# A change to a kernel

A Trainium2 kernel in raw Bass. Each change is traced through the code before it is run; then its result is given, and at the end why.

## The inputs

From the reference program:

~~~python
kernel_name = 'mk_vit_tower_d1_tok_img256_r4_06f017'
~~~

The reference program's inputs, by name, type and shape:

~~~text
x: float32 [32, 3, 64, 64]
L0_tok_W: float32 [64, 768]
L0_tok_b: float32 [64]
L0_attn_ln_g: float32 [64]
L0_attn_ln_b: float32 [64]
L0_attn_w_qkv: float32 [64, 768]
L0_attn_w_out: float32 [256, 64]
L0_attn_b_out: float32 [64]
L0_attn_res_kernel: float32 [8, 1, 33, 1]
L0_ffn_Wg: float32 [64, 8]
L0_ffn_bg: float32 [8]
L0_ffn_W1: float32 [8, 64, 128]
L0_ffn_b1: float32 [8, 128]
L0_ffn_W2: float32 [8, 128, 64]
L0_ffn_b2: float32 [8, 64]
~~~

## The kernel

This version passes the check below. Parts that the changes do not touch are left out, as marked.

~~~python
from contextlib import ExitStack
import numpy as np
import concourse.bass as bass
from concourse import mybir
F32 = mybir.dt.float32
BF16 = mybir.dt.bfloat16
F16 = mybir.dt.float16
ALU = mybir.AluOpType
ACT = mybir.ActivationFunctionType
AX = mybir.AxisListType.X
IMAGES = 32
TOKENS = 16
PADS = 112
ROWS = TOKENS + 1
PER_TILE = 7
TILES = -(-IMAGES // PER_TILE)
D = 64
HEADS = 8
DH = 32
CHUNKS = 6
EXPERTS = 8
# ... lines 22 to 24 left out
BLOCKS = [min(PER_TILE, IMAGES - PER_TILE * t) for t in range(TILES)]
R = [ROWS * n for n in BLOCKS]
OFF = [ROWS * PER_TILE * t for t in range(TILES)]
RMAX = R[0]
ALL_ROWS = ROWS * IMAGES
C = HEADS * ROWS
WIDE = 128
S = 256.0
FAR = float(2.0 ** 100)
SHIFT = 7.0 / 4.0
UNITS = [11.0 / 8.0, -27.0 / 16.0, 51.0 / -64.0 + SHIFT * 27.0 / 8.0, -51.0 / 64.0, -51.0 / 64.0 - 4.0 * SHIFT]
# ... lines 36 to 38 left out
CST = dict(ident=128, blocks=RMAX, wcol=ROWS, wsym=ROWS, eye=ROWS, selw=PER_TILE,
           before=EXPERTS * EXPERTS, farl=RMAX, farr=RMAX)
def starts(widths):
    out, at = {}, 0
# ... lines 43 to 46 left out
def vit_layer(nc, x_in, p128_in, p65_in, p119_in, b2_in, cst_in, out):
    with ExitStack() as ctx:
        def sb(name, shape, dt=F32):
            return ctx.enter_context(nc.sbuf_tensor(name, shape, dt))
        def sem(name):
            return ctx.enter_context(nc.semaphore(name))
        x_sb = sb("x_sb", [128, CHUNKS * ALL_ROWS])
        col128, n128 = starts(P128)
        col65, n65 = starts(P65)
        col119, n119 = starts(P119)
        colc, nc_ = starts(CST)
        p128 = sb("p128", [128, n128])
        p65 = sb("p65", [128, n65])
        p119 = sb("p119", [RMAX, n119])
# ... lines 61 to 64 left out
        def v65(name, rows=D):
            return p65[0:rows, col65[name][0]:col65[name][1]]
        def v119(name):
            return p119[:, col119[name][0]:col119[name][1]]
        def const(name, rows=128):
            return cst[0:rows, colc[name][0]:colc[name][1]]
        tokw = v128("tokw").rearrange("p (c e) -> p c e", c=CHUNKS)
        wvT = v128("wvT").rearrange("p (c e) -> p c e", c=2)
        woutbd = v128("woutbd").rearrange("p (c n) -> p c n", c=2)
        w2 = v128("w2").rearrange("p (e d) -> p e d", e=EXPERTS)
        wqk = v65("wqk", 128).rearrange("p (c m) -> p c m", c=4)
        toep = v119("toep").rearrange("p (h c) -> p h c", h=HEADS)
        ident = const("ident")
# ... lines 78 to 82 left out
        moments = sb("moments", [RMAX, TILES, 2])
        powarg = sb("powarg", [RMAX, TILES, 2])
        rstd = sb("rstd", [RMAX, TILES, 2])
# ... lines 86 to 96 stand in the diff
        e = sb("e", [RMAX, 2, HEADS, ROWS])
        z = sb("z", [RMAX, 2, HEADS])
        rz = sb("rz", [RMAX, 2, HEADS])
# ... lines 100 to 106 left out
        bd = sb("bd", [RMAX, TILES, 2, HEADS, WIDE], F16)
        qbd = sb("qbd", [RMAX, TILES, 2, HEADS, WIDE], F16)
        aT16 = sb("aT16", [RMAX, TILES, 2, HEADS, ROWS], F16)
        a16 = sb("a16", [RMAX, TILES, 2, HEADS, ROWS], F16)
        x16 = sb("x16", [RMAX, TILES, 2, HEADS, ROWS], F16)
        q16 = sb("q16", [RMAX, TILES, 2, HEADS, ROWS], F16)
        times = sb("times", [128, 3, 128], F16)
        units = sb("units", [RMAX, len(UNITS), HEADS + 2, ROWS], F16)
        blocks16 = sb("blocks16", [RMAX, RMAX], F16)
        unit16 = sb("unit16", [RMAX, ROWS], F16)
        xm = sb("xm", [RMAX, TILES, HEADS, ROWS])
# ... lines 118 to 124 stand in the diff
        wlast = sb("wlast", [2 * D, PAIR])
        zT = sb("zT", [128, TILES, RMAX])
        gate = sb("gate", [RMAX, EXPERTS])
# ... lines 128 to 135 left out
        ffnT = sb("ffnT", [2 * D, 2, RMAX])
        attT = sb("attT", [2 * D, 2, RMAX])
        twice = sb("twice", [2 * D, D])
# ... lines 139 to 150 stand in the diff
        def B_ATT(t): return 2 + t % 2
        def B_FFN(t): return 3 if t == TILES - 1 else 0
        AT_TURNED = 128
        B_MISC, B_UP, B_PICK = 1, 4, 6
        x_in_sem = [sem(f"x_loaded{t}") for t in range(TILES)]
        tokw_loaded, wv_loaded, p65_loaded = sem("tokw_loaded"), sem("wv_loaded"), sem("p65_loaded")
        p119_loaded, cst_loaded, ffn_loaded = sem("p119_loaded"), sem("cst_loaded"), sem("ffn_loaded")
# ... lines 158 to 165 stand in the diff
        q_made, x_made = sem("q_made"), sem("x_made")
        mix_done, att_done, zt_done, gate_done = (sem(n) for n in ("mix_done", "att_done", "zt_done", "gate_done"))
        mix_half = sem("mix_half")
        up_done, pickT_done, pickb_done, ffn_done = (sem(n) for n in (
            "up_done", "pickT_done", "pickb_done", "ffn_done"))
        ffnT_done, ffnT_ready, attT_done, attT_ready = (sem(n) for n in (
            "ffnT_done", "ffnT_ready", "attT_done", "attT_ready"))
        dve_step = sem("dve_step")
        setup_done, choose_step, units_ready = sem("setup_done"), sem("choose_step"), sem("units_ready")
        times_ready, twice_ready, onehot_ready = sem("times_ready"), sem("twice_ready"), sem("onehot_ready")
        emb_read, arg_ready, xc_ready = sem("emb_read"), sem("arg_ready"), sem("xc_ready")
        k_ready, score_ready, score_read = sem("k_ready"), sem("score_ready"), sem("score_read")
        a_ready, abd_ready = sem("a_ready"), sem("abd_ready")
        peak_ready, peak1_ready = sem("peak_ready"), sem("peak1_ready")
        ah_ready = sem("ah_ready")
        abd_act_ready = sem("abd_act_ready")
        al_ready = sem("al_ready")
        xh_ready, xl_ready, xbd_ready, xbd_act_ready = (sem(n) for n in (
            "xh_ready", "xl_ready", "xbd_ready", "xbd_act_ready"))
        qh_ready, ql_ready, qbd_ready, qbd_act_ready = (sem(n) for n in (
            "qh_ready", "ql_ready", "qbd_ready", "qbd_act_ready"))
        scale_ready = sem("scale_ready")
        mix_ready, mixbd_ready, mixbd_act_ready = sem("mix_ready"), sem("mixbd_ready"), sem("mixbd_act_ready")
        h2_read, arg2_ready, zn_ready = sem("h2_read"), sem("arg2_ready"), sem("zn_ready")
        gate_read, pick_ready, pickT_ready, hidm_ready, res_ready = (sem(n) for n in (
            "gate_read", "pick_ready", "pickT_ready", "hidm_ready", "res_ready"))
        wvo_ready, xnT_ready, qk_ready, v_ready, e_ready = (sem(n) for n in (
            "wvo_ready", "xnT_ready", "qk_ready", "v_ready", "e_ready"))
        cols_ready, gram_read, at_ready = sem("cols_ready"), sem("gram_read"), sem("at_ready")
        zT_ready, hid_ready = sem("zT_ready"), sem("hid_ready")
        pool_setup, rstd_ready, rstd2_ready, base_ready, base_step = (sem(n) for n in (
            "pool_setup", "rstd_ready", "rstd2_ready", "base_ready", "base_step"))
        def x_tile(t, c):
            at = CHUNKS * OFF[t] + c * R[t]
# ... lines 200 to 202 left out
        def mask(t, heads=HEADS):
            m = const("blocks", R[t])[:, 0:R[t]].rearrange("p (g c) -> p g c", c=ROWS)
            return m[:, None, :, :].broadcast_to([R[t], heads, BLOCKS[t], ROWS])
        def spread(engine_tt, dst, src, t, n):
            r = slice(0, R[t])
            shape = [R[t], 2 * HEADS, n, ROWS]
            m = blocks16[r, 0:n * ROWS].rearrange("p (g c) -> p g c", c=ROWS)
            return engine_tt(
                dst[r, t, :, :, 0:n * ROWS].rearrange("p s h (g c) -> p (s h) g c", c=ROWS),
                src[r, t].rearrange("p s h c -> p (s h) c")[:, :, None, :].broadcast_to(shape),
                m[:, None, :, :].broadcast_to(shape), ALU.mult)
# ... lines 214 to 223 stand in the diff
                 ("zn", zn[:, :, :, D - 1:D], 1.0), ("wz", wz[D:, 0:EXPERTS], 0.0), ("wlast", wlast[:], 0.0),
                 ("qbd", qbd[:, 0:TILES - 1, :, :, RMAX:], 0.0), ("qbd", qbd[:, TILES - 1, :, :, R[-1]:], 0.0)]
        def filled(name):
            return max(n + 1 for n, fill in enumerate(fills) if fill[0] == name)
        @block.sync
        def _(sp):
            sp.dma_start(p128[:, 0:CHUNKS * D], p128_in[:, 0:CHUNKS * D]).then_inc(tokw_loaded, 16)
            for t in range(TILES):
                cols = slice(CHUNKS * OFF[t], CHUNKS * (OFF[t] + R[t]))
                sp.dma_start(x_sb[:, cols], x_in[:, cols]).then_inc(x_in_sem[t], 16)
            sp.dma_start(p119[:, D:], p119_in[:, D:]).then_inc(p119_loaded, 16)
            sp.dma_start(p128[:, col128["w2"][0]:], p128_in[:, col128["w2"][0]:]).then_inc(ffn_loaded, 16)
            first = slice(col65["wg"][0], col65["w1"][0] + EXPERTS // 2 * HIDDEN)
            second = slice(col65["w1"][0] + EXPERTS // 2 * HIDDEN, n65)
            for rows, cols, at in ((0, first, 0), (D, second, EXPERTS)):
                sp.dma_start(wz[rows:rows + D - 1, at:], p65_in[0:D - 1, cols]).then_inc(wz_loaded, 16)
                sp.dma_start(wz[rows + D - 1:rows + D, at:], p65_in[D:D + 1, cols]).then_inc(wz_loaded, 16)
            sp.wait_ge(pool_setup, filled("wlast"))
            for rows, cols, at in ((0, first, 0), (D, second, EXPERTS)):
                sp.dma_start(wlast[rows:rows + D - 1, at:], p65_in[D - 1:D, cols].broadcast_to(
                    [D - 1, cols.stop - cols.start])).then_inc(wz_loaded, 16)
            sp.wait_ge(pool_setup, filled("b2"))
            sp.dma_start(b2[0:EXPERTS, :], b2_in).then_inc(bias_loaded, 16)
            for t in range(TILES):
                sp.wait_ge(res_ready, t + 1)
                sp.dma_start(out[OFF[t]:OFF[t] + R[t], :], res[0:R[t], t, :]).then_inc(stored, 16)
            sp.wait_ge(stored, 16 * TILES)
        @block.gpsimd
        def _(pool):
            def fill(n):
                if n:
                    pool.wait_ge(pool_setup, n)
                nc.gpsimd.memset(fills[n][1], fills[n][2]).then_inc(pool_setup, 1)
# ... lines 257 to 264 left out
            def base_of(t):
                r = slice(0, R[t])
                if t == 0:
                    pool.wait_ge(p119_loaded, 16)
# ... lines 269 to 271 left out
                nc.gpsimd.tensor_tensor(base[r, t, :], h[r, t, :], v119("bout")[r, :],
                                        ALU.add).then_inc(base_step, 1)
                pool.wait_ge(base_step, 2 * t + 2)
                nc.gpsimd.tensor_tensor(base[r, t, :], base[r, t, :], h2[r, t, :],
                                        ALU.add).then_inc(base_ready, 1)
            pool.wait_ge(pool_setup, group_ends[0])
            rstd_of(0)
            for s in range(TILES + 1):
                if s + 1 < len(group_ends):
# ... lines 281 to 283 left out
                    pool.wait_ge(pool_setup, group_ends[s + 1])
# ... lines 285 to 288 left out
            pool.wait_ge(pool_setup, filled("wz"))
            pool.wait_ge(wz_loaded, 6 * 16)
            nc.gpsimd.tensor_tensor(wz[:, :], wz[:, :], wlast[:, :], ALU.subtract).then_inc(wz_ready, 1)
            for t in range(TILES):
                r = slice(0, R[t])
                pool.wait_ge(arg2_ready, t + 1)
                nc.gpsimd.tensor_tensor(rstd[r, t, 0:1], powarg[r, t, 0:1], exponent[r, 0:1],
                                        ALU.pow).then_inc(rstd2_ready, 1)
        @block.scalar
# ... lines 298 to 346 stand in the diff
                        scale=const("blocks", R[t])[:, ROWS * g:ROWS * g + 1])
                return last
            def spread_a(t):
# ... lines 350 to 367 stand in the diff
            for n, factor in enumerate(UNITS):
                nc.scalar.activation(units[:, n, 1:HEADS + 1], const("eye", RMAX)[:, None, :].broadcast_to([RMAX, HEADS, ROWS]),
                                     ACT.Copy, scale=factor * S / 7.5).then_inc(units_ready, 1)
            for n, factor in enumerate((S, -3.5 * S, -3.375 * S)):
                nc.scalar.activation(times[:, n, :], ident, ACT.Copy, scale=factor).then_inc(times_ready, 1)
            for half in range(2):
                rows = slice(D * half, D * half + D)
                nc.scalar.copy(twice[rows, :], ident[rows, rows]).then_inc(twice_ready, 1)
# ... lines 376 to 387 stand in the diff
                    softmax_exp(s - 1)
                if s >= 2:
                    columns_out(s - 2)
# ... lines 391 to 402 stand in the diff
            def first_x(t, count):
                r = slice(0, R[t])
                act.wait_ge(x_made, count)
                nc.scalar.activation(x16[r, t, 0], ps[r, B_ITER(t), AT_SQUARE:AT_SQUARE + C].rearrange("p (h c) -> p h c", c=ROWS),
# ... lines 407 to 413 stand in the diff
                nc.scalar.activation(q16[r, t, 0], ps[r, B_ITER(t), AT_SQUARE:AT_SQUARE + C].rearrange("p (h c) -> p h c", c=ROWS),
# ... lines 415 to 421 stand in the diff
                start_x(t)
                if t >= 1:
                    spread_x(t - 1, t)
# ... lines 425 to 437 left out
            def spread_mix(t):
                r = slice(0, R[t])
                act.wait_ge(mix_ready, t + 1)
                for g in range(BLOCKS[t] - MIX_ACT_BLOCKS[t], BLOCKS[t]):
                    last = nc.scalar.activation(mixbd[r, t, :, ROWS * g:ROWS * g + ROWS], mix[r, t], ACT.Copy,
                                                scale=const("blocks", R[t])[:, ROWS * g:ROWS * g + 1])
                last.then_inc(mixbd_act_ready, 1)
# ... lines 445 to 466 left out
            def pick_out(t):
# ... lines 468 to 471 left out
                src = bank(B_MISC, EXPERTS, R[t])
# ... lines 473 to 518 left out
        def _(dve):
            steps = [0]
            def own(instruction):
                steps[0] += 1
                instruction.then_inc(dve_step, 1)
                dve.wait_ge(dve_step, steps[0])
            tt, ts, stt = nc.vector.tensor_tensor, nc.vector.tensor_scalar, nc.vector.scalar_tensor_tensor
            def layernorm_stats(t, src):
                r = slice(0, R[t])
                own(nc.vector.bn_stats(stats[r, t, :], src))
                own(nc.vector.bn_aggr(moments[r, t, :], stats[r, t, :]))
# ... lines 530 to 536 stand in the diff
            def embed(t):
                r = slice(0, R[t])
                if t == 0:
                    dve.wait_ge(tokb_loaded, 16)
                dve.wait_ge(emb_done, t + 1)
                tt(h[r, t, :], bank(B_EMB, R[t], D), v119("tokb")[r, :], ALU.add).then_inc(emb_read, 1)
                dve.wait_ge(emb_read, t + 1)
                layernorm_stats(t, h[r, t, :])
                ts(powarg[r, t, 0:1], moments[r, t, 1:2], EPS, None, ALU.add).then_inc(arg_ready, 1)
                ts(powarg[r, t, 1:2], moments[r, t, 1:2], 1.0 + EPS, EPS * EPS, ALU.mult, ALU.add
                   ).then_inc(arg_ready, 1)
# ... lines 548 to 567 stand in the diff
            def softmax(t):
                r = slice(0, R[t])
                p = t % 2
                wcol = const("wcol", R[t])[:, None, :].broadcast_to([R[t], HEADS, ROWS])
                wsym = const("wsym", R[t])[:, None, :].broadcast_to([R[t], HEADS, ROWS])
                dve.wait_ge(e_ready, t + 1)
                own(tt(e[r, p], e[r, p], wcol, ALU.mult))
                own(nc.vector.tensor_reduce(z[r, p, :], e[r, p], AX, ALU.add))
                own(nc.vector.reciprocal(rz[r, p, :], z[r, p, :]))
                own(tt(e[r, p], e[r, p], rz[r, p, :, None].broadcast_to([R[t], HEADS, ROWS]), ALU.mult))
                tt(a[r, t], e[r, p], wsym, ALU.mult).then_inc(a_ready, 1)
                dve.wait_ge(a_ready, t + 1)
                nc.vector.tensor_copy(a16[r, t, 0], a[r, t]).then_inc(ah_ready, 1)
            def spread_a(t):
                r = slice(0, R[t])
                if t == 0:
                    dve.wait_ge(setup_done, 4)
# ... lines 585 to 591 stand in the diff
                pads = colw[0:rows, t0:t0 + n, :, 0:1].rearrange("p t h c -> p (t h) c")
                own(ts(pads, pads, PADS ** -0.5, None, ALU.mult))
                own(nc.vector.tensor_reduce(peaks[0:rows, t0:t0 + n],
                                            colw[0:rows, t0:t0 + n].rearrange("p t h c -> p t (h c)"),
                                            AX, ALU.max))
# ... lines 597 to 599 left out
            for s in range(TILES + 2):
# ... lines 601 to 608 left out
                if 1 <= s <= TILES:
                    if s == 1:
                        dve.wait_ge(pool_setup, filled("peaks"))
# ... lines 612 to 616 left out
            nc.vector.tensor_reduce(peak[:, :], peaks[:, :], AX, ALU.max).then_inc(peak_ready, 1)
            dve.wait_ge(peakT_done, 1)
            nc.vector.tensor_reduce(peak1[:, :], bank(B_PEAK, 1, PER_TILE), AX, ALU.max).then_inc(peak1_ready, 1)
            dve.wait_ge(peakb_done, 1)
            nc.vector.reciprocal(rscale[:, :], bank(B_PEAK, RMAX, 1)).then_inc(scale_ready, 1)
# ... lines 622 to 626 left out
            def second_x(t, count):
                r = slice(0, R[t])
                dve.wait_ge(xh_ready, count)
                stt(x16[r, t, 1], ps[r, B_ITER(t), AT_SQUARE:AT_SQUARE + C].rearrange("p (h c) -> p h c", c=ROWS), -0.25 / S,
                    x16[r, t, 0], ALU.mult, ALU.subtract).then_inc(xl_ready, 1)
            def spread_x(t, count):
                dve.wait_ge(xl_ready, count)
                spread(tt, bd, x16, t, BLOCKS[t] - ACT_BLOCKS[t]).then_inc(xbd_ready, 1)
            def second_q(t, count):
                r = slice(0, R[t])
                dve.wait_ge(qh_ready, count)
                stt(q16[r, t, 1], ps[r, B_ITER(t), AT_SQUARE:AT_SQUARE + C].rearrange("p (h c) -> p h c", c=ROWS), 1.0 / S,
                    q16[r, t, 0], ALU.mult, ALU.subtract).then_inc(ql_ready, 1)
            def spread_q(t, count):
                dve.wait_ge(ql_ready, count)
                spread(tt, qbd, q16, t, BLOCKS[t] - ACT_BLOCKS[t]).then_inc(qbd_ready, 1)
            dve.wait_ge(scale_ready, 1)
            dve.wait_ge(gram_read, TILES)
# ... lines 645 to 659 left out
                        spread_q(TILES - 1, it * TILES + TILES)
                    else:
                        spread_x(t - 1, it * TILES + (TILES + t))
            def mix_out(t):
                r = slice(0, R[t])
                if t == 0:
# ... lines 666 to 672 stand in the diff
                r, n = slice(0, R[t]), BLOCKS[t] - MIX_ACT_BLOCKS[t]
                shape = [R[t], HEADS, n, ROWS]
                dve.wait_ge(mix_ready, t + 1)
                m = const("blocks", R[t])[:, 0:n * ROWS].rearrange("p (g c) -> p g c", c=ROWS)
                tt(mixbd[r, t, :, 0:n * ROWS].rearrange("p h (g c) -> p h g c", c=ROWS),
                   mix[r, t][:, :, None, :].broadcast_to(shape), m[:, None, :, :].broadcast_to(shape), ALU.mult
# ... lines 679 to 780 left out
        def _(pe):
            mm = nc.tensor.matmul
            def parts_product(out, stationary, moving):
                steps = [(stationary[:, i], moving[:, j]) for i in range(stationary.shape[1])
                         for j in range(moving.shape[1])]
                for i, (lhsT, rhs) in enumerate(steps):
                    last = mm(out, lhsT, rhs, start=(i == 0), stop=(i == len(steps) - 1))
                return last
# ... lines 789 to 796 stand in the diff
                if t == 0:
                    pe.wait_ge(tokw_loaded, 16)
# ... lines 799 to 802 left out
                for c in range(CHUNKS):
                    last = mm(bank(B_EMB, R[t], D), x_tile(t, c), tokw[:, c, :],
                              start=(c == 0), stop=(c == CHUNKS - 1))
                last.then_inc(emb_done, 1)
            def turn(t):
# ... lines 808 to 854 stand in the diff
                if t >= 1:
                    pe.wait_ge(cols_ready, t)
                pe.wait_ge(emb_read, min(t + 4, TILES))
                mm(ps[0:BLOCKS[t], B_COLS, AT_COLS:AT_COLS + C], const("selw", R[t])[:, 0:BLOCKS[t]],
                   a[r, t].rearrange("p h c -> p (h c)"), start=True, stop=True).then_inc(cols_done, 1)
                if t == 0:
# ... lines 861 to 886 stand in the diff
                for _ in range(n):
                    mm(bank(b, 128, 3 * 128), times[:, 0, :], times[:, :, :].rearrange("p n c -> p (n c)"),
                       start=True, stop=True)
            def keep_clock_up(n):
                for _ in range(n):
                    mm(bank(B_IDLE, 128, 512), xnT[:, 0:128], xnT[:, 0:512], start=True, stop=True)
            pe.wait_ge(pool_setup, filled("xnT"))
# ... lines 894 to 896 left out
            for s in range(TILES + 2):
# ... lines 898 to 901 left out
                elif s + 1 < TILES:
# ... lines 903 to 906 left out
                    scores(s - 1)
                if s == 1:
# ... lines 909 to 928 stand in the diff
            def times_unit(t, n, parts):
                r = slice(0, R[t])
                for i in range(2):
                    mm(ps[:, B_ITER(t), AT_SQUARE:AT_SQUARE + C], times[r, n, :],
                       parts[r, t, i].rearrange("p h c -> p (h c)"), start=False, stop=False)
            def add_unit(t, n):
                r = slice(0, R[t])
                mm(ps[:, B_ITER(t), 0:C + 2 * ROWS], times[r, 0, :], units[r, n].rearrange("p h c -> p (h c)"),
# ... lines 937 to 939 left out
            def add_square(t, spread_parts, parts):
                r = slice(0, R[t])
                for k in range(HEADS):
                    real = AT_SQUARE + k * ROWS
                    for i in range(2):
                        for j in range(2):
                            out = beside(t, real, AT_SQUARE + C) if j == 0 else beside(t, 0, real)
                            last = mm(out, spread_parts[r, t, i, k, :], parts[r, t, :, k, :],
                                      start=False, stop=(k == HEADS - 1 and i + j == 2))
                return last
            def first_square(t, count, first):
# ... lines 951 to 957 left out
                pe.wait_ge(xbd_act_ready, count)
                add_square(t, bd, x16).then_inc(q_made, 1)
            def second_square(t, count, unit):
# ... lines 961 to 965 left out
                add_square(t, qbd, q16).then_inc(x_made, 1)
# ... lines 967 to 978 left out
            def mix_of(t):
                r = slice(0, R[t])
                pe.wait_ge(xbd_ready, TILES * ITERS + t + 1)
                pe.wait_ge(xbd_act_ready, TILES * ITERS + t + 1)
# ... lines 983 to 986 left out
                halves = ps[:, B_MIX(t), 0:2 * C].rearrange("p (s h c) -> p s h c", s=2, c=ROWS)
                for k in range(HEADS):
                    for i in range(2):
                        last = mm(halves[:, :, k, :], bd[r, t, i, k, :], aT16[r, t, :, k, :],
                                  start=(i == 0), stop=(i == 1))
                last.then_inc(mix_done, 1)
            for t in range(TILES - 1):
                second_square(t, TILES * (ITERS - 1) + t + 1, 4)
            mix_of(0)
            second_square(TILES - 1, TILES * ITERS, 4)
# ... lines 997 to 1002 stand in the diff
                pe.wait_ge(mixbd_act_ready, t + 1)
                if t >= 2:
# ... lines 1005 to 1012 stand in the diff
                if t == 0:
                    pe.wait_ge(twice_ready, 2)
                pe.wait_ge(attT_ready, t + 1)
                mm(ps[0:R[t], B_ATT(t), AT_TURNED:AT_TURNED + D], attT[:, t % 2, 0:R[t]], twice[:, :], start=True, stop=True
                   ).then_inc(att_done, 1)
            def turn_z(t):
# ... lines 1019 to 1021 left out
                nc.tensor.transpose(bank(B_MISC, 2 * D, R[t]), zn[0:R[t], t].rearrange("p s d -> p (s d)"),
                                    ident[0:R[t], 0:R[t]]).then_inc(zt_done, 1)
# ... lines 1024 to 1031 left out
            def up(t):
                if t >= 1:
                    pe.wait_ge(hid_ready, 2 * t)
                for k in range(EXPERTS // 2):
                    hidden = slice(EXPERTS + k * HIDDEN, EXPERTS + (k + 1) * HIDDEN)
                    low = mm(ps[:, B_UP, k * R[t]:(k + 1) * R[t]], wz[0:D, hidden], zT[0:D, t, 0:R[t]],
                             start=True, stop=True)
                    high = mm(ps[:, B_UP + 1, k * R[t]:(k + 1) * R[t]], wz[D:, hidden], zT[D:, t, 0:R[t]],
                              start=True, stop=True)
                low.then_inc(up_done, 1)
                high.then_inc(up_done, 1)
# ... lines 1043 to 1046 left out
            def picks(t):
# ... lines 1048 to 1051 left out
                for half in range(2):
                    if t >= 1:
                        pe.wait_ge(hidm_ready, 2 * (t - 1) + half + 1)
                    for k in range(4):
                        last = mm(ps[:, B_PICK + half, k * R[t]:(k + 1) * R[t]], onehot[:, 4 * half + k, :],
                                  pickTb[:, t % 2, 0:R[t]], start=True, stop=True)
                    last.then_inc(pickb_done, 1)
            def down(t):
# ... lines 1060 to 1065 left out
                low, high = ps[0:D, B_FFN(t), 0:R[t]], ps[D:2 * D, B_FFN(t), 0:R[t]]
                mm(low, b2[:, :], pickT[:, t % 2, 0:R[t]], start=True, stop=False)
                for k in range(0, EXPERTS, 2):
# ... lines 1069 to 1071 left out
                    last = mm(high, w2[:, k + 1, :], hidm[:, t % 2, k + 1, 0:R[t]], start=(k == 0), stop=(k == 6))
# ... lines 1073 to 1111 left out
def shape_constants():
# ... lines 1113 to 1124 left out
    farl, farr = np.zeros((128, RMAX)), np.zeros((128, RMAX))
# ... lines 1126 to 1132 left out
    cols, n = starts(CST)
# ... lines 1134 to 1137 left out
def pack(rows, widths, parts):
    cols, n = starts(widths)
# ... lines 1140 to 1143 left out
def kernel(x, L0_tok_W, L0_tok_b, L0_attn_ln_g, L0_attn_ln_b, L0_attn_w_qkv, L0_attn_w_out, L0_attn_b_out,
# ... lines 1145 to 1151 left out
    rows = np.zeros((CHUNKS, 128, IMAGES, ROWS), np.float32)
    rows[..., 1:] = patches
    rows = rows.reshape(CHUNKS, 128, ALL_ROWS).transpose(1, 0, 2)
# ... lines 1155 to 1158 left out
    toep = np.zeros((PER_TILE, ROWS, HEADS, ROWS), np.float32)
# ... lines 1160 to 1162 left out
    p128 = pack(128, P128, dict(
        tokw=W.T.reshape(CHUNKS, 128, D).transpose(1, 0, 2).reshape(128, -1),
        wvT=w_qkv[:, 2 * HEADS * DH:].T.reshape(2, 128, D).transpose(1, 0, 2).reshape(128, -1),
        woutbd=wout_bd.reshape(2, 128, 4 * D).transpose(1, 0, 2).reshape(128, -1),
        w2=W2.transpose(1, 0, 2).reshape(HIDDEN, -1)))
    p65 = pack(D + 1, P65, dict(
        wqk=w_qkv[:, :2 * HEADS * DH],
        ln=np.stack([g, b], axis=1),
        wg=np.concatenate([Wg, bg[None, :]], axis=0),
        w1=np.concatenate([W1.transpose(1, 0, 2).reshape(D, -1), b1.reshape(1, -1)], axis=0)))
    p119 = pack(RMAX, P119, dict(
        tokb=np.broadcast_to(tok_b, (RMAX, D)), bout=np.broadcast_to(b_out, (RMAX, D)),
        toep=toep.reshape(RMAX, -1)))
# ... lines 1176 to 1184 left out
~~~

## The check

Each version is built for the chip and then run in the instruction-level simulator with its race detector on. The run must end, and the outputs must be finite and agree with the reference within bounds. A version can fail by a data race, a semaphore race, a deadlock, NaN or inf, wrong values, a read of memory that it has not written, or a refusal by the build. The simulator fills memory that was never written with NaN and refuses most reads of bytes that still belong to an earlier tile. The race detector takes semaphore waits and drains, with what follows from them, as order. Queue order serves between TensorE's matmuls and transposes, except in the row-tile case below; on another engine it does not order a compute instruction's write after an earlier compute instruction's read, whatever the distance. It also counts as data races, when nothing orders them, two engines on one PSUM bank and 32-partition quadrant, reads included; two matmuls from different row tiles of one tiling mode into one bank and quadrant; and two Pool instructions in which different Q7 cores both read or both write the same 16 partitions, the cores being counted from each operand's start partition. A wait on an engine's compute instruction covers its earlier compute instructions. Most reads of SBUF or PSUM bytes last written under another tensor's name are refused, padding included.

## Change 1, to the kernel above

~~~diff
--- before.py
+++ after.py
@@ -86,11 +86,11 @@
         exponent = sb("exponent", [RMAX, 2])
         zero = sb("zero", [RMAX, HEADS])
         warm = sb("warm", [RMAX, 2])
-        xc = sb("xc", [RMAX, TILES, D])
+        xc = sb("xc", [RMAX, TILES, 2, D])
         xnT = sb("xnT", [128, ALL_ROWS])
         qT = sb("qT", [128, 2, 2, RMAX])
-        kT = sb("kT", [128, 2, 2, 4, RMAX])
-        wvo = sb("wvo", [128, HEADS * D])
+        kT = sb("kT", [128, 2, 2, RMAX])
+        wvo = sb("wvo", [128, HEADS // 2 * D])
         v = sb("v", [RMAX, TILES, HEADS * D])
         score = sb("score", [RMAX, 2, HEADS, ROWS])
         smax = sb("smax", [RMAX, 2, HEADS])
@@ -118,7 +118,7 @@
         mix = sb("mix", [RMAX, TILES, HEADS, ROWS])
         mixbd = sb("mixbd", [RMAX, TILES, HEADS, RMAX])
         farl = sb("farl", [128, RMAX], BF16)
-        farr = sb("farr", [128, 4, RMAX], BF16)
+        farr = sb("farr", [128, 2, RMAX], BF16)
         zn = sb("zn", [RMAX, TILES, 2, D])
         PAIR = EXPERTS + EXPERTS // 2 * HIDDEN
         wz = sb("wz", [2 * D, PAIR])
@@ -139,12 +139,11 @@
         ps = ctx.enter_context(nc.psum_tensor("ps", [128, 8, 512], F32))
         def bank(b, rows, cols):
             return ps[0:rows, b, 0:cols]
-        B_EMB, B_K, B_V = 0, 1, 2
+        B_EMB, B_KQV, AT_Q, AT_V = 0, 1, 128, 256
         B_COLS, AT_COLS = 0, D
         B_SCORE = 3
-        B_XT, B_GRAM, B_Q, AT_Q = 5, 5, 5, 256
-        B_AT = 6
-        B_WVO, B_PEAK, B_IDLE = 6, 0, 7
+        B_TURN, AT_TURN = 7, C
+        B_WVO, B_PEAK, B_IDLE = 7, 0, 7
         def B_ITER(t): return 2 + t
         AT_SQUARE = ROWS
         def B_MIX(t): return (0, 1, 7, 6, 0)[t]
@@ -158,8 +157,8 @@
         bias_loaded, tokb_loaded = sem("bias_loaded"), sem("tokb_loaded")
         wz_loaded, wz_ready = sem("wz_loaded"), sem("wz_ready")
         stored = sem("stored")
-        wvo_done, emb_done, xt_done, k_done, q_done, v_done = (sem(n) for n in (
-            "wvo_done", "emb_done", "xt_done", "k_done", "q_done", "v_done"))
+        wvo_done, emb_done, xt_done, q_done, v_done = (sem(n) for n in (
+            "wvo_done", "emb_done", "xt_done", "q_done", "v_done"))
         score_done, cols_done, gram_done, at_done = (sem(n) for n in (
             "score_done", "cols_done", "gram_done", "at_done"))
         peakT_done, peakb_done = sem("peakT_done"), sem("peakb_done")
@@ -214,10 +213,11 @@
         def by_image(ap):
             return ap.rearrange("p h (g c) -> p h g c", c=ROWS)
         ACT_BLOCKS = [2] * (TILES - 1) + [1]
+        A_ACT_BLOCKS = [3] * (TILES - 1) + [1]
         MIX_ACT_BLOCKS = [3] * (TILES - 1) + [1]
         block = ctx.enter_context(nc.Block())
-        fills = [("exponent", exponent[:], -0.5), ("xnT", xnT[:], 0.0), ("p65", p65[D:, 0:col65["wg"][0]], 0.0),
-                 ("wvo", wvo[D:, :], 0.0), ("units", units[:, :, 0, :], 0.0), ("units", units[:, :, HEADS + 1, :], 0.0), ("kT", kT[:], 0.0),
+        fills = [("exponent", exponent[:], -0.5), ("xnT", xnT[:], 0.0),
+                 ("units", units[:, :, 0, :], 0.0), ("units", units[:, :, HEADS + 1, :], 0.0),
                  ("peaks", peaks[:], 0.0), ("ones1", ones1[:], 1.0 / S), ("zero", zero[:], 0.0),
                  ("bd", bd[:, 0:TILES - 1, :, :, RMAX:], 0.0), ("bd", bd[:, TILES - 1, :, :, R[-1]:], 0.0),
                  ("b2", b2[:], 0.0), ("pickT", pickT[:], 0.0), ("pickTb", pickTb[:], 0.0),
@@ -298,49 +298,43 @@
         def _(act):
             act.dma_start(p119[:, 0:D], p119_in[:, 0:D]).then_inc(tokb_loaded, 16)
             act.dma_start(cst[:, :], cst_in).then_inc(cst_loaded, 16)
-            early = slice(0, col65["w1"][0])
-            act.dma_start(p65[0:D, early], p65_in[0:D, early]).then_inc(p65_loaded, 16)
+            early = slice(0, col65["wg"][0])
+            for half in range(2):
+                act.dma_start(p65[D * half:D * half + D, early], p65_in[0:D, early]).then_inc(p65_loaded, 16)
             wv = slice(col128["wvT"][0], col128["w2"][0])
             act.dma_start(p128[:, wv], p128_in[:, wv]).then_inc(wv_loaded, 16)
-            ln = v65("ln")
+            ln = v65("ln", 128)
             act.wait_ge(pool_setup, filled("exponent"))
             nc.scalar.activation(warm[:, :], exponent[:, :], ACT.Exp)
             def turned(t):
                 if t == 0:
-                    act.wait_ge(p65_loaded, 16)
+                    act.wait_ge(p65_loaded, 32)
                     act.wait_ge(pool_setup, filled("xnT"))
                 act.wait_ge(xt_done, t + 1)
                 cols = slice(OFF[t], OFF[t] + R[t])
                 nc.scalar.activation(
-                    xnT[0:D, cols].rearrange("p (n s) -> p n s", s=ROWS)[:, :, 1:ROWS],
-                    bank(B_XT, D, R[t]).rearrange("p (n s) -> p n s", s=ROWS)[:, :, 1:ROWS],
+                    xnT[:, cols].rearrange("p (n s) -> p n s", s=ROWS)[:, :, 1:ROWS],
+                    bank(B_TURN, 2 * D, R[t]).rearrange("p (n s) -> p n s", s=ROWS)[:, :, 1:ROWS],
                     ACT.Identity, bias=ln[:, 1:2], scale=ln[:, 0:1]).then_inc(xnT_ready, 1)
             def q_k_out(t):
                 p = t % 2
-                if t == 0:
-                    act.wait_ge(pool_setup, filled("kT"))
-                act.wait_ge(k_done, t + 1)
+                act.wait_ge(q_done, t + 1)
                 if t >= 2:
-                    act.wait_ge(score_done, 2 * (t - 1))
-                for j in range(4):
-                    rows = slice(DH * j, DH * j + DH)
-                    nc.scalar.copy(kT[rows, p, :, j, 0:R[t]],
-                                   bank(B_K, 128, 2 * R[t])[rows].rearrange("p (c n) -> p c n", c=2)
-                                   ).then_inc(qk_ready, 1)
-                act.wait_ge(q_done, t + 1)
-                nc.scalar.activation(qT[:, p, :, 0:R[t]],
-                                     ps[:, B_Q, AT_Q:AT_Q + 2 * R[t]].rearrange("p (c n) -> p c n", c=2),
+                    act.wait_ge(score_done, t - 1)
+                nc.scalar.copy(kT[:, p, :, 0:R[t]], ps[:, B_KQV:B_KQV + 2, 0:R[t]]).then_inc(qk_ready, 1)
+                nc.scalar.activation(qT[:, p, :, 0:R[t]], ps[:, B_KQV:B_KQV + 2, AT_Q:AT_Q + R[t]],
                                      ACT.Copy, scale=DH ** -0.5).then_inc(qk_ready, 1)
             def v_out(t):
                 r = slice(0, R[t])
                 act.wait_ge(v_done, t + 1)
-                nc.scalar.copy(v[r, t, :], bank(B_V, R[t], HEADS * D)).then_inc(v_ready, 1)
+                nc.scalar.copy(v[r, t, :].rearrange("p (g n) -> p g n", g=2), ps[r, B_KQV:B_KQV + 2, AT_V:AT_V + 4 * D]
+                               ).then_inc(v_ready, 1)
             def softmax_exp(t):
                 act.wait_ge(score_ready, t + 1)
                 nc.scalar.activation(e[0:R[t], t % 2], score[0:R[t], t % 2], ACT.Exp).then_inc(e_ready, 1)
-            def spread_last(dst, src, t):
-                r = slice(0, R[t])
-                for g in range(BLOCKS[t] - ACT_BLOCKS[t], BLOCKS[t]):
+            def spread_last(dst, src, t, n):
+                r = slice(0, R[t])
+                for g in range(BLOCKS[t] - n, BLOCKS[t]):
                     last = nc.scalar.activation(
                         dst[r, t, :, :, ROWS * g:ROWS * g + ROWS].rearrange("p s h c -> p (s h) c"),
                         src[r, t].rearrange("p s h c -> p (s h) c"), ACT.Copy,
@@ -350,18 +344,18 @@
                 if t == 0:
                     act.wait_ge(cst_loaded, 16)
                 act.wait_ge(al_ready, t + 1)
-                spread_last(bd, a16, t).then_inc(abd_act_ready, 1)
+                spread_last(bd, a16, t, A_ACT_BLOCKS[t]).then_inc(abd_act_ready, 1)
             def columns_out(t):
                 act.wait_ge(cols_done, t + 1)
                 nc.scalar.copy(colw[0:BLOCKS[t], t], ps[0:BLOCKS[t], B_COLS, AT_COLS:AT_COLS + C].rearrange(
                     "p (h c) -> p h c", c=ROWS)).then_inc(cols_ready, 1)
             def gram_out(t):
                 act.wait_ge(gram_done, t + 1)
-                nc.scalar.copy(xm[0:R[t], t], bank(B_GRAM, R[t], C).rearrange(
+                nc.scalar.copy(xm[0:R[t], t], bank(B_TURN, R[t], C).rearrange(
                     "p (h c) -> p h c", c=ROWS)).then_inc(gram_read, 1)
             def turned_a(t):
                 act.wait_ge(at_done, t + 1)
-                nc.scalar.copy(aT16[0:R[t], t].rearrange("p s h c -> p (s h c)"), bank(B_AT + t % 2, R[t], 2 * C)
+                nc.scalar.copy(aT16[0:R[t], t].rearrange("p s h c -> p (s h c)"), ps[0:R[t], B_TURN, AT_TURN:AT_TURN + 2 * C]
                                ).then_inc(at_ready, 1)
             act.wait_ge(cst_loaded, 16)
             act.wait_ge(pool_setup, filled("units"))
@@ -376,12 +370,13 @@
             nc.scalar.copy(onehot[:, :, :], ident[:, 0:EXPERTS][:, :, None].broadcast_to([128, EXPERTS, HIDDEN])
                            ).then_inc(onehot_ready, 1)
             def wvo_out():
-                act.wait_ge(pool_setup, filled("wvo"))
                 act.wait_ge(wvo_done, 1)
-                nc.scalar.copy(wvo[0:D, :], bank(B_WVO, D, HEADS * D)).then_inc(wvo_ready, 1)
+                nc.scalar.copy(wvo[:, :], bank(B_WVO, 128, 4 * D)).then_inc(wvo_ready, 1)
             for s in range(TILES + 2):
                 if s < TILES:
                     turned(s)
+                if s == 1:
+                    v_out(0)
                 if s >= 2:
                     spread_a(s - 2)
                 if 1 <= s <= TILES:
@@ -391,12 +386,12 @@
                     gram_out(s - 2)
                 if s < TILES:
                     q_k_out(s)
+                if s == 0:
+                    wvo_out()
+                elif s < TILES:
+                    v_out(s)
                 if s >= 2:
                     turned_a(s - 2)
-                if s == 0:
-                    wvo_out()
-                if s < TILES:
-                    v_out(s)
             def start_x(t):
                 r = slice(0, R[t])
                 nc.scalar.activation(x16[r, t, 0], xm[r, t], ACT.Copy, scale=rscale[r, 0:1]).then_inc(xh_ready, 1)
@@ -407,7 +402,7 @@
                                      ACT.Copy, scale=-0.25 / S).then_inc(xh_ready, 1)
             def spread_x(t, count):
                 act.wait_ge(xl_ready, count)
-                spread_last(bd, x16, t).then_inc(xbd_act_ready, 1)
+                spread_last(bd, x16, t, ACT_BLOCKS[t]).then_inc(xbd_act_ready, 1)
             def first_q(t, count):
                 r = slice(0, R[t])
                 act.wait_ge(q_made, count)
@@ -415,7 +410,7 @@
                                      ACT.Copy, scale=1.0 / S).then_inc(qh_ready, 1)
             def spread_q(t, count):
                 act.wait_ge(ql_ready, count)
-                spread_last(qbd, q16, t).then_inc(qbd_act_ready, 1)
+                spread_last(qbd, q16, t, ACT_BLOCKS[t]).then_inc(qbd_act_ready, 1)
             nc.scalar.activation(warm[:, :], exponent[:, :], ACT.Gelu)
             act.wait_ge(scale_ready, 1)
             for t in range(TILES):
@@ -530,7 +525,7 @@
             def masks():
                 dve.wait_ge(cst_loaded, 16)
                 nc.vector.tensor_copy(farl[:, :], const("farl")).then_inc(setup_done, 1)
-                nc.vector.tensor_copy(farr[:, :, :], const("farr")[:, None, :].broadcast_to([128, 4, RMAX])
+                nc.vector.tensor_copy(farr[:, :, :], const("farr")[:, None, :].broadcast_to([128, 2, RMAX])
                                       ).then_inc(setup_done, 1)
                 nc.vector.tensor_copy(blocks16[:, :], const("blocks", RMAX)).then_inc(setup_done, 1)
                 ts(unit16[:, :], const("eye", RMAX), 0.0, None, ALU.is_gt).then_inc(setup_done, 1)
@@ -548,20 +543,19 @@
             def normalise(t):
                 r = slice(0, R[t])
                 dve.wait_ge(rstd_ready, t + 1)
-                ts(xc[r, t, :], h[r, t, :], moments[r, t, 0:1], rstd[r, t, 1:2], ALU.subtract, ALU.mult
+                ts(xc[r, t], h[r, t, None, :].broadcast_to([R[t], 2, D]), moments[r, t, 0:1], rstd[r, t, 1:2], ALU.subtract, ALU.mult
                    ).then_inc(xc_ready, 1)
             def scores_out(t):
                 r = slice(0, R[t])
                 p = t % 2
                 if t >= 2:
                     dve.wait_ge(e_ready, t - 1)
-                for c in range(2):
-                    dve.wait_ge(score_done, 2 * t + c + 1)
-                    nc.vector.tensor_reduce(
-                        score[r, p, 4 * c:4 * c + 4, :],
-                        bank(B_SCORE + c, R[t], 4 * R[t]).rearrange("p (h g c) -> p h c g", h=4, c=ROWS),
-                        AX, ALU.max).then_inc(score_read, 1)
-                dve.wait_ge(score_read, 2 * (t + 1))
+                dve.wait_ge(score_done, t + 1)
+                own(nc.vector.tensor_reduce(
+                    score[r, p],
+                    ps[r, B_SCORE:B_SCORE + 4, :].rearrange("p b (c n) -> p (b c) n", c=2)[:, :, 0:R[t]].rearrange(
+                        "p h (g c) -> p h c g", c=ROWS),
+                    AX, ALU.max))
                 own(nc.vector.tensor_reduce(smax[r, p, :], score[r, p], AX, ALU.max))
                 tt(score[r, p], score[r, p], smax[r, p, :, None].broadcast_to([R[t], HEADS, ROWS]),
                    ALU.subtract).then_inc(score_ready, 1)
@@ -585,7 +579,7 @@
                 dve.wait_ge(ah_ready, t + 1)
                 tt(a16[r, t, 1], a[r, t], a16[r, t, 0], ALU.subtract).then_inc(al_ready, 1)
                 dve.wait_ge(al_ready, t + 1)
-                spread(tt, bd, a16, t, BLOCKS[t] - ACT_BLOCKS[t]).then_inc(abd_ready, 1)
+                spread(tt, bd, a16, t, BLOCKS[t] - A_ACT_BLOCKS[t]).then_inc(abd_ready, 1)
             def column_peaks(tiles, rows):
                 n = len(tiles)
                 t0 = tiles[0]
@@ -666,7 +660,8 @@
                     dve.wait_ge(p119_loaded, 16)
                 dve.wait_ge(mix_done, t + 1)
                 halves = bank(B_MIX(t), R[t], 2 * C).rearrange("p (s h c) -> p s h c", s=2, c=ROWS)
-                stt(mix[r, t], halves[:, 0], 1.0 / S, toep[r], ALU.mult, ALU.add).then_inc(mix_half, 1)
+                stt(mix[r, t].rearrange("p (j c) n -> p j c n", c=2), halves[:, 0].rearrange("p (j c) n -> p j c n", c=2), 1.0 / S,
+                    toep[r].rearrange("p (c j) n -> p j c n", c=2), ALU.mult, ALU.add).then_inc(mix_half, 1)
                 dve.wait_ge(mix_half, t + 1)
                 stt(mix[r, t], halves[:, 1], 1.0 / S, mix[r, t], ALU.mult, ALU.add).then_inc(mix_ready, 1)
             def spread_mix(t):
@@ -789,8 +784,7 @@
             def w_v_w_out():
                 pe.wait_ge(wv_loaded, 16)
                 for c in range(2):
-                    last = mm(ps[0:D, B_WVO, c * 4 * D:(c + 1) * 4 * D], wvT[:, c, :], woutbd[:, c, :],
-                              start=True, stop=True)
+                    last = mm(ps[D * c:D * c + D, B_WVO, 0:4 * D], wvT[:, c, :], woutbd[:, c, :], start=True, stop=True)
                 last.then_inc(wvo_done, 1)
             def embed(t):
                 pe.wait_ge(x_in_sem[t], 16)
@@ -808,47 +802,52 @@
                 pe.wait_ge(xc_ready, t + 1)
                 if t == 0:
                     pe.wait_ge(cst_loaded, 16)
+                if t == 1:
+                    pe.wait_ge(wvo_ready, 1)
+                if t >= 3:
+                    pe.wait_ge(gram_read, t - 2)
+                    pe.wait_ge(at_ready, t - 2)
+                nc.tensor.transpose(bank(B_TURN, 2 * D, R[t]), xc[0:R[t], t].rearrange("p s d -> p (s d)"), ident[0:R[t], 0:R[t]]
+                                    ).then_inc(xt_done, 1)
+            def half(g):
+                return slice(D * g, D * g + D)
+            def project_k_q(t):
+                cols = slice(OFF[t], OFF[t] + R[t])
+                pe.wait_ge(xnT_ready, t + 1)
+                if t == 0:
+                    pe.wait_ge(p65_loaded, 32)
                 if t >= 1:
-                    pe.wait_ge(qk_ready, 5 * t)
-                nc.tensor.transpose(bank(B_XT, D, R[t]), xc[0:R[t], t, :], ident[0:R[t], 0:R[t]]
-                                    ).then_inc(xt_done, 1)
-            def project_k_q(t):
-                cols = xnT[:, OFF[t]:OFF[t] + R[t]]
-                pe.wait_ge(xnT_ready, t + 1)
-                if t == 0:
-                    pe.wait_ge(p65_loaded, 16)
-                if t >= 1:
-                    pe.wait_ge(qk_ready, 5 * t)
-                for c in range(2):
-                    last = mm(ps[:, B_K, c * R[t]:(c + 1) * R[t]], wqk[:, 2 + c, :], cols, start=True, stop=True)
-                last.then_inc(k_done, 1)
-                if t >= 2:
-                    pe.wait_ge(gram_read, t - 1)
-                for c in range(2):
-                    at = AT_Q + c * R[t]
-                    last = mm(ps[:, B_Q, at:at + R[t]], wqk[:, c, :], cols, start=True, stop=True)
+                    pe.wait_ge(v_ready, t)
+                for which, at in ((1, 0), (0, AT_Q)):
+                    for c in range(2):
+                        last = mm(ps[:, B_KQV + c, at:at + R[t]], wqk[half(c), 2 * which + c, :], xnT[half(c), cols],
+                                  start=True, stop=True)
                 last.then_inc(q_done, 1)
             def project_v(t):
-                cols = xnT[:, OFF[t]:OFF[t] + R[t]]
-                if t == 0:
-                    pe.wait_ge(pool_setup, filled("wvo"))
+                cols = slice(OFF[t], OFF[t] + R[t])
+                if t == 0:
                     pe.wait_ge(wvo_ready, 1)
-                if t >= 1:
-                    pe.wait_ge(v_ready, t)
-                mm(bank(B_V, R[t], HEADS * D), cols, wvo[:, :], start=True, stop=True).then_inc(v_done, 1)
+                    pe.wait_ge(qk_ready, 2)
+                for g in range(2):
+                    last = mm(ps[0:R[t], B_KQV + g, AT_V:AT_V + 4 * D], xnT[half(g), cols], wvo[half(g), :], start=True, stop=True)
+                last.then_inc(v_done, 1)
             def scores(t):
                 p = t % 2
-                pe.wait_ge(qk_ready, 5 * (t + 1))
+                pe.wait_ge(qk_ready, 2 * (t + 1))
                 if t == 0:
                     pe.wait_ge(setup_done, 2)
+                if t >= 1:
+                    pe.wait_ge(score_ready, t)
+                for j in range(4):
+                    rows = slice(DH * j, DH * j + DH)
+                    out = ps[0:R[t], B_SCORE + j, :].rearrange("p (c n) -> p c n", c=2)[:, :, 0:R[t]]
+                    mm(out, farl[rows, 0:R[t]], farr[rows, :, 0:R[t]], start=True, stop=False)
                 for c in range(2):
-                    if t >= 1:
-                        pe.wait_ge(score_read, 2 * (t - 1) + c + 1)
-                    out = bank(B_SCORE + c, R[t], 4 * R[t])
-                    mm(out.rearrange("p (h n) -> p h n", h=4), farl[:, 0:R[t]], farr[:, :, 0:R[t]],
-                       start=True, stop=False)
-                    mm(out.rearrange("p (h n) -> p h n", h=4), qT[:, p, c, 0:R[t]], kT[:, p, c, :, 0:R[t]],
-                       start=False, stop=True).then_inc(score_done, 1)
+                    for j in range(4):
+                        rows = slice(DH * j, DH * j + DH)
+                        last = mm(ps[0:R[t], B_SCORE + j, 256 * c:256 * c + R[t]], qT[rows, p, c, 0:R[t]], kT[rows, p, c, 0:R[t]],
+                                  start=False, stop=(c == 1))
+                last.then_inc(score_done, 1)
             def gram(t):
                 r = slice(0, R[t])
                 pe.wait_ge(a_ready, t + 1)
@@ -861,26 +860,25 @@
                     pe.wait_ge(pool_setup, filled("bd"))
                 if t >= 1:
                     pe.wait_ge(gram_read, t)
+                    pe.wait_ge(at_ready, t)
                 pe.wait_ge(xnT_ready, min(t + 3, TILES))
-                pe.wait_ge(qk_ready, 5 * min(t + 2, TILES))
                 if t == TILES - 1:
-                    stream(5, B_K)
+                    stream(5, B_KQV)
                 pe.wait_ge(abd_ready, t + 1)
                 pe.wait_ge(abd_act_ready, t + 1)
                 for k in range(HEADS):
-                    last = parts_product(ps[:, B_GRAM, k * ROWS:(k + 1) * ROWS], bd[r, t, :, k],
+                    last = parts_product(ps[:, B_TURN, k * ROWS:(k + 1) * ROWS], bd[r, t, :, k],
                                          a16[r, t, :, k])
                 last.then_inc(gram_done, 1)
             def turn_a(t):
                 r = slice(0, R[t])
                 if t == 0:
                     pe.wait_ge(setup_done, 4)
-                if t >= 2:
-                    pe.wait_ge(at_ready, t - 1)
+                pe.wait_ge(gram_read, t + 1)
                 for part in range(2):
                     for k in range(HEADS):
-                        at = (part * HEADS + k) * ROWS
-                        last = mm(ps[:, B_AT + t % 2, at:at + ROWS], bd[r, t, part, k, :], unit16[r, :],
+                        at = AT_TURN + (part * HEADS + k) * ROWS
+                        last = mm(ps[:, B_TURN, at:at + ROWS], bd[r, t, part, k, :], unit16[r, :],
                                   start=True, stop=True)
                 last.then_inc(at_done, 1)
             def stream(n, b):
@@ -909,20 +907,22 @@
                     project_v(0)
                 if s == TILES + 1:
                     pe.wait_ge(times_ready, 3)
-                    stream(9, B_K)
+                    pe.wait_ge(v_ready, TILES)
+                    stream(9, B_KQV)
                 if s >= 2:
                     gram(s - 2)
-                    turn_a(s - 2)
                 if 1 <= s < TILES:
                     project_k_q(s)
                     project_v(s)
+                if s >= 2:
+                    turn_a(s - 2)
             pe.wait_ge(peak_ready, 1)
             nc.tensor.transpose(bank(B_PEAK, 1, PER_TILE), peak[:, :], ident[0:PER_TILE, 0:PER_TILE]
                                 ).then_inc(peakT_done, 1)
-            stream(3, B_K)
+            stream(3, B_KQV)
             pe.wait_ge(peak1_ready, 1)
             mm(bank(B_PEAK, RMAX, 1), ones1[:, :], peak1[:, :], start=True, stop=True).then_inc(peakb_done, 1)
-            stream(7, B_K)
+            stream(7, B_KQV)
             pe.wait_ge(v_ready, TILES)
             pe.wait_ge(at_ready, TILES)
             pe.wait_ge(pool_setup, filled("qbd"))
@@ -997,6 +997,9 @@
             mix_of(1)
             mix_of(2)
             stream(3, B_ATT(0))
+            def v_of(t, k):
+                head = HEADS // 2 * (k % 2) + k // 2
+                return v[0:R[t], t, head * D:(head + 1) * D]
             def attention(t):
                 r = slice(0, R[t])
                 pe.wait_ge(mixbd_ready, t + 1)
@@ -1005,8 +1008,8 @@
                     pe.wait_ge(h2_read, t - 1)
                 low, high = ps[0:D, B_ATT(t), 0:R[t]], ps[D:2 * D, B_ATT(t), 0:R[t]]
                 for k in range(0, HEADS, 2):
-                    mm(low, v[r, t, k * D:(k + 1) * D], mixbd[r, t, k, 0:R[t]], start=(k == 0), stop=(k == HEADS - 2))
-                    last = mm(high, v[r, t, (k + 1) * D:(k + 2) * D], mixbd[r, t, k + 1, 0:R[t]],
+                    mm(low, v_of(t, k), mixbd[r, t, k, 0:R[t]], start=(k == 0), stop=(k == HEADS - 2))
+                    last = mm(high, v_of(t, k + 1), mixbd[r, t, k + 1, 0:R[t]],
                               start=(k == 0), stop=(k == HEADS - 2))
                 last.then_inc(attT_done, 1)
             def turn_attention(t):
~~~

### Trace

1. Hunks in order.
- Buffers: `xc` gains a doubled axis; `kT` loses its 4-way padding; `wvo` is halved; `farr` goes from 4 copies to 2.
- PSUM map: K, Q and V share banks 1 and 2 (columns 0, 128, 256). Transposes, gram and turned A share bank 7, with A at column 136. `B_WVO` is 7. Scores use banks 3 to 6.
- `k_done` is removed. `A_ACT_BLOCKS` is added. The fills of `p65`, `wvo` and `kT` go.
- ACT: two `p65` DMAs, and new `turned`, `q_k_out`, `v_out`, `spread_last`, `turned_a`, `wvo_out` and loop order.
- DVE: `farr`, `xc` and score reduction reshaped; `toep` permuted in `mix_out`.
- PE: `w_v_w_out`, `turn`, the projections, `scores`, `gram`, `turn_a`, the streams and the V head order.

2. Sizes: TILES = 5, BLOCKS = 7,7,7,7,4, R = 119 (last 68), C = 136. In a KQV bank K ends at 119, Q at 128+119 = 247 and V at 256+256 = 512, so one 2 KiB bank holds all three. In bank 7, A ends at 136+272 = 408. SBUF shrinks overall (`kT` 16 to 4 blocks, `wvo` 512 to 256 columns), so space is no concern.

3. Is the second half of `p65` written before use? `act.dma_start(p65[D * half:D * half + D, early]...)` runs twice on `p65_loaded`, and both `turned(0)` and `project_k_q(0)` wait for 32. That is the full count of both transfers, so an early partial count cannot pass. `wqk` and `ln` lie before `wg`, judging by the old fill's own slice. The later weights reach `wz` from DRAM by separate DMAs.

4. Are the projection operands consistent? `xc` holds two copies, so its transpose has 128 rows, and `turned` writes all 128 rows of `xnT`; the pad column stays at the fill's zero. For K, `wqk[half(c), 2 + c, :]` is K chunk c; for Q it is chunk c. The row halves of lhsT and rhs match. Row tile 0 goes to bank 1 and row tile 64 to bank 2, so two row tiles do not meet in one bank here. The same holds in `project_v`, where g selects both the row half and the bank.

5. Who reads banks 1 and 2 while PE writes them? Trace t = 0. PE does `project_k_q(0)` and `q_done` becomes 1. ACT reads K, then Q, and `qk_ready` becomes 2. `project_v(0)` has `pe.wait_ge(qk_ready, 2)`, so its V writes come after both reads. Tile 0 is ordered.

6. Now t = 1. In step s = 1 the loop issues `project_k_q(s)` and then `project_v(s)` directly after it. `project_k_q(1)` waits `xnT_ready` 2 and `v_ready` 1, writes columns 0:119 and 128:247 of banks 1 and 2, and raises `q_done` to 2. `project_v(1)` then has only its `if t == 0:` block, which is skipped. Both V matmuls therefore issue without any semaphore wait, into `ps[0:119, B_KQV + g, 256:512]`.

7. Meanwhile ACT's `q_k_out(1)` waits `q_done` 2 and executes `nc.scalar.copy(kT[...], ps[:, B_KQV:B_KQV + 2, 0:R[t]])`, then the Q activation on the same two banks. Its other wait, for `score_done`, applies only from t = 2. Nothing makes ACT wait for V: `v_done` is awaited only in `v_out(1)`, after these reads. Nothing makes PE wait for the reads either: `qk_ready` 4 is first awaited in `scores(1)`, which follows in a later step. Does using other columns save it? The Trainium skill, on the PSUM page, says a collision is counted by bank and 32-partition quadrant, even for disjoint columns, and that a TensorE write against a ScalarE read on the same pair raises it. Quadrants 0 to 3 are shared in both banks.

8. Could an earlier event order them? `v_ready` 1 comes from `v_out(0)`, before `q_k_out(1)`, so it says nothing of tile 1's reads. For t = 2, `project_k_q(2)` waits `v_ready` 2, again the preceding tile; then `project_v(2)` runs without a wait beside `q_k_out(2)`. At t = 4 the pair repeats on 68 partitions. Four of the five tiles are exposed.

9. Bank 7. `turn(t)` for t >= 3 waits `gram_read` and `at_ready` t-2. At t = 3 that is 1, from gram(0) in step 2; the removed `qk_ready, 5 * t` wait implies that `turn(t)` sits after step t-1, so no cycle appears. `gram(t)` waits `xnT_ready` and the previous `gram_read` and `at_ready`; `turn_a` waits `gram_read` t+1. These order the sharing. Where `w_v_w_out` is called relative to `turn(0)` is left out, so that sharing stays open; `turn(1)` shows the wait for `wvo_ready`.

10. Deadlock? ACT in step 1 runs `turned(1)`, `v_out(0)`, the softmax, `q_k_out(1)`, `v_out(1)`. PE's `project_v(0)` needs `qk_ready` 2 and `wvo_ready` 1, both from ACT step 0. `project_k_q(1)` needs `v_ready` 1, which ACT supplies before it waits for `q_done` 2. In step 2, gram, projections and `turn_a` on PE match `gram_out`, `q_k_out`, `v_out` and `turned_a` on ACT. No circle shows.

11. Scores: row tile j always writes bank 3+j, both for the far mask and for QK, so accumulation stays within one row tile; start clears the bank once, before both c windows. Each slice needs `farl` rows 32j to 32j+31 to hold the mask, and the lines that build them are left out. `score_ready` t covers the DVE reads before reuse.

12. Head order: score index 2j+c stands for head 4c+j. `toep` read as `(c j)` to `j c`, and `head = 4 * (k % 2) + k // 2`, agree with it. `A_ACT_BLOCKS` is used on both ACT and DVE for A, and `ACT_BLOCKS` for x and q, so the block spans complement each other.

13. Forecast: the first fault met is at tile 1, where TensorE's V matmuls and ScalarE's K/Q reads touch banks 1 and 2 with no order in either direction. It is visible in printed lines and independent of the omitted ones. The race detector should report a PSUM bank conflict; the unseen `w_v_w_out` position and `farl` contents rank below it.

Verdict before the run: it fails with a data race (chance of passing: 4 in 100).

### Result

The version was refused by the build.

~~~text
AssertionError: scalar_tensor_tensor: in1 lowers to [[264, 119], [17, 4], [68, 2], [1, 17]], which has 3 free dimensions of more than one element; the compiler back end takes at most two besides the partition dimension (contiguous dimensions merge: slice or rearrange the operand so that they do, or issue one scalar_tensor_tensor per outer index) (the compiler back end: "ScalarTensorTensor instruction requires 2D or 3D inputs")
  line 1184, in kernel: vit_layer(nc, *args, out)
  line 513, in vit_layer: @block.vector
  line 687, in _: mix_out(0)
  line 663, in mix_out: stt(mix[r, t].rearrange("p (j c) n -> p j c n", c=2), halves[:, 0].rearrange("p (j c) n -> p j c n", c=2), 1.0 / S,
~~~

## Trying a fix

The message refuses `in1` of the first `stt` in `mix_out(0)`. `p119` has 64+64+136 = 264 columns, hence `[264, 119]`. The rewritten view of `toep`, `(c j) n -> j c n`, has steps 17, 68 and 1 over counts 4, 2 and 17. No two neighbours merge, so three free dimensions remain, where the message allows two. Step 12 judged only the head order. A repair needs one instruction per c: then `toep` supplies four contiguous heads, while `mix` and `halves` step 34 over j. The second instruction alone must raise `mix_half`, which keeps its count. The other printed `stt` operands merge to two dimensions or fewer. The race of steps 6 to 8 is mended too: `project_v` has to await `qk_ready` for every tile.

~~~diff
--- before.py
+++ after.py
@@ -661,6 +661,9 @@
                 dve.wait_ge(mix_done, t + 1)
                 halves = bank(B_MIX(t), R[t], 2 * C).rearrange("p (s h c) -> p s h c", s=2, c=ROWS)
-                stt(mix[r, t].rearrange("p (j c) n -> p j c n", c=2), halves[:, 0].rearrange("p (j c) n -> p j c n", c=2), 1.0 / S,
-                    toep[r].rearrange("p (c j) n -> p j c n", c=2), ALU.mult, ALU.add).then_inc(mix_half, 1)
+                for c in range(2):
+                    last = stt(mix[r, t].rearrange("p (j c) n -> p j c n", c=2)[:, :, c],
+                               halves[:, 0].rearrange("p (j c) n -> p j c n", c=2)[:, :, c], 1.0 / S,
+                               toep[r, HEADS // 2 * c:HEADS // 2 * (c + 1)], ALU.mult, ALU.add)
+                last.then_inc(mix_half, 1)
                 dve.wait_ge(mix_half, t + 1)
                 stt(mix[r, t], halves[:, 1], 1.0 / S, mix[r, t], ALU.mult, ALU.add).then_inc(mix_ready, 1)
@@ -828,5 +831,5 @@
                 if t == 0:
                     pe.wait_ge(wvo_ready, 1)
-                    pe.wait_ge(qk_ready, 2)
+                pe.wait_ge(qk_ready, 2 * t + 2)
                 for g in range(2):
                     last = mm(ps[0:R[t], B_KQV + g, AT_V:AT_V + 4 * D], xnT[half(g), cols], wvo[half(g), :], start=True, stop=True)
~~~

Each `stt` now has at most two free dimensions, and the wait on `mix_half` covers both. `project_v(t)` starts after the K and Q reads of its tile; ScalarE reaches those reads without needing V of that tile, so the wait closes no circle. The TensorE block had not been built when the message came, so another fault may show there. The place of `w_v_w_out` and the rows of `farl` are left out and remain the main risk. Chance of passing: 66 in 100.

The patched version passed the check.

The run confirms that the split `stt` pair builds and that the whole passes; it was not run on a chip. Both hunks ran together, so the race of steps 6 to 8 is not proven alone. The patch cures the refusal and keeps the change, adding one instruction per tile and giving up `project_v`'s freedom to start before the K and Q reads. "has to await" is too strong: for `t >= 1`, ScalarE waiting for V would also order them. "A repair needs one instruction per c" is too strong as well: `kernel` could pack `toep` in the new head order, and one `stt` would then read it as a single run.

## Why change 1 failed

The message states the deciding rule: `scalar_tensor_tensor` takes at most two dimensions besides the partition dimension, and contiguous ones merge. Those of more than one element merge only where the outer step equals the inner step times the inner count. The earlier kernel gave plain `toep[r]`, one run of 136. It also held K, V and Q in banks 1, 2 and 5, so V shared no bank with the K and Q reads.

On a chip. The build refuses this version, so no program exists and nothing reaches a chip.

The trace in hindsight. Step 12 is true on head order but stopped short. It followed the values of "`toep` read as `(c j)` to `j c`" without asking whether the instruction could take the view; the shapes needed are printed. Step 13 is false in its forecast, and so is the verdict: the first fault met was not a data race but a build refusal, which comes before any run.

The race of steps 6 to 8 was never run without the added wait, so no run reported it. Its reasoning follows the printed code: for t >= 1 `project_v(t)` waits for nothing while `q_k_out(t)` reads banks 1 and 2. In the patched version the wait for `qk_ready` puts the V matmuls after those reads.

Step 9 inferred the place of `turn(t)` from a removed wait. Step 9 left the place of `w_v_w_out` open and step 11 the rows of `farl`; the patched version passed with both as they stood.

To carry over. When a change gives an operand of `scalar_tensor_tensor` a new view, by `rearrange` or otherwise, write out its [step, count] pairs, merge those that are contiguous, and check that at most two free dimensions of more than one element remain.
